# A change to a kernel

A Trainium2 kernel in raw Bass. Each change is traced through the code before it is run; then its result is given, and at the end why.

## The inputs

From the reference program:

~~~python
kernel_name = 'mk_prb_d1_jaxref_r4_c64dc7'
_drawn_inputs = setup_inputs
def setup_inputs(seed: int=0):
    np.random.seed(seed)
    _w = jnp.asarray
    def _L0_attn_setup():
        import jax, jax.numpy as jnp
        import numpy as np
        DIM = 256
        EPS = 1e-05
        def _layernorm(x, w, b):
            mu = jnp.mean(x, axis=-1, keepdims=True)
            var = jnp.mean(jnp.square(x - mu), axis=-1, keepdims=True)
            return (x - mu) * jax.lax.rsqrt(var + EPS) * w + b
        key = jax.random.key(seed)
        ks = jax.random.split(key, 7)
        C = DIM
        x = jax.random.normal(ks[0], (4, 1024, C), dtype=jnp.float32)
        norm_w = jnp.ones((C,), dtype=jnp.float32)
        norm_b = jnp.zeros((C,), dtype=jnp.float32)
        s = 1.0 / np.sqrt(C)
        qkv_w = jax.random.uniform(ks[1], (3 * C, C), dtype=jnp.float32, minval=-s, maxval=s)
        qkv_b = jax.random.uniform(ks[2], (3 * C,), dtype=jnp.float32, minval=-s, maxval=s)
        proj_w = jax.random.uniform(ks[3], (C, C), dtype=jnp.float32, minval=-s, maxval=s)
        proj_b = jax.random.uniform(ks[4], (C,), dtype=jnp.float32, minval=-s, maxval=s)
        return {'x': x, 'norm_w': norm_w, 'norm_b': norm_b, 'qkv_w': qkv_w, 'qkv_b': qkv_b, 'proj_w': proj_w, 'proj_b': proj_b}
    _L0_attn_in = _L0_attn_setup()
    def _L0_ffn_setup():
        import jax, jax.numpy as jnp
        import numpy as np
        B, S, D, H, E = (8, 512, 256, 1024, 16)
        key = jax.random.key(seed)
        ks = jax.random.split(key, 4)
        sd = 1.0 / np.sqrt(D).astype(np.float32)
        sh = 1.0 / np.sqrt(H).astype(np.float32)
        return {'x': jax.random.normal(ks[0], (B, S, D), jnp.float32), 'Wg': jax.random.normal(ks[1], (D, E), jnp.float32) * sd, 'bg': jnp.zeros((E,), jnp.float32), 'W1': jax.random.normal(ks[2], (E, D, H), jnp.float32) * sd, 'b1': jnp.zeros((E, H), jnp.float32), 'W2': jax.random.normal(ks[3], (E, H, D), jnp.float32) * sh, 'b2': jnp.zeros((E, D), jnp.float32)}
    _L0_ffn_in = _L0_ffn_setup()
    _d = {'L0_attn_x': _L0_attn_in['x'], 'L0_attn_norm_w': _L0_attn_in['norm_w'], 'L0_attn_norm_b': _L0_attn_in['norm_b'], 'L0_attn_qkv_w': _L0_attn_in['qkv_w'], 'L0_attn_qkv_b': _L0_attn_in['qkv_b'], 'L0_attn_proj_w': _L0_attn_in['proj_w'], 'L0_attn_proj_b': _L0_attn_in['proj_b'], 'L0_ffn_Wg': _L0_ffn_in['Wg'], 'L0_ffn_bg': _L0_ffn_in['bg'], 'L0_ffn_W1': _L0_ffn_in['W1'], 'L0_ffn_b1': _L0_ffn_in['b1'], 'L0_ffn_W2': _L0_ffn_in['W2'], 'L0_ffn_b2': _L0_ffn_in['b2']}
    _x0 = _d['L0_attn_x']
    _d['L0_attn_x'] = jax.random.normal(jax.random.fold_in(jax.random.key(seed), 1), (4, 2048, 256), dtype=_x0.dtype)
    del _x0
    return _d
def setup_inputs(seed=0):
    import zlib
    import numpy as np
    out = dict(_drawn_inputs(seed))
    spreads = {'L0_attn_norm_w': (1.0, 0.2),
     'L0_attn_norm_b': (0.0, 0.1),
     'L0_ffn_bg': (0.0, 0.8),
     'L0_ffn_b1': (0.0, 0.8),
     'L0_ffn_b2': (0.0, 2.0)}
    factors = {'L0_attn_proj_b': 50.537, 'L0_ffn_Wg': 6.164, 'L0_ffn_W1': 7.359, 'L0_ffn_W2': 6.08}
    for name, (base, spread) in spreads.items():
        noise = np.random.default_rng([zlib.crc32(name.encode()), seed]).standard_normal(out[name].shape)
        drawn = base * np.exp(spread * noise) if base else spread * noise
        out[name] = jnp.asarray(drawn.astype(out[name].dtype))
    for name, factor in factors.items():
        out[name] = (out[name] * factor).astype(out[name].dtype)
    return out
~~~

## The kernel

This version passes the check below. Parts that the changes do not touch are left out, as marked.

~~~python
from contextlib import ExitStack
import concourse.bass as bass
from concourse import mybir
from concourse.alu_op_type import AluOpType as ALU
ACT = mybir.ActivationFunctionType
F32 = mybir.dt.float32
F32R = mybir.dt.float32r
U32 = mybir.dt.uint32
AX = mybir.AxisListType.X
P = 128
NB = 4
T = 2048
C = 256
KC = C // P
J = T // P
PAIRS = J // 2
E = 16
H = 1024
HC = H // P
NTOK = NB * T
CAP = -(-NTOK // E)
S = CAP // P
EPS = 1e-5
# ... lines 24 to 29 stand in the diff
    xrows = x.rearrange("b t c -> (b t) c")
    orows = out.rearrange("b t c -> (b t) c")
    xb = x.rearrange("b (p j) c -> b p j c", j=J)
    ob = out.rearrange("b (p j) c -> b p j c", j=J)
    with ExitStack() as ctx:
        def sb(name, shape, dt=F32, stack=None):
            return (stack or ctx).enter_context(nc.sbuf_tensor(name, shape, dt))
        def sem(name):
            return ctx.enter_context(nc.semaphore(name))
        def two(name, shape, dt=F32, stack=None):
            return [sb(f"{name}{q}", shape, dt, stack) for q in range(2)]
        bank = [ctx.enter_context(nc.psum_tensor(f"bank{n}", [P, 512], F32)) for n in range(8)]
        tr_ps, g_ps, lg_ps, o_ps = bank[0:2], bank[2:4], bank[4:6], bank[6:8]
        h_ps, y_ps, xt_ps = bank[0:4], bank[4:6], bank[6:8]
        ident = sb("ident", [P, P])
        tri = sb("tri", [P, P])
        ones = sb("ones", [P, P])
# ... lines 47 to 51 left out
        wp = sb("wp", [P, KC, C])
        wpT = sb("wpT", [P, KC, C])
# ... lines 54 to 57 left out
        bp = sb("bp", [P, C])
        AT = sb("AT", [P, KC, C + 1])
        Acol = sb("Acol", [P, KC])
        Alast = sb("Alast", [P, 1])
        Bm = sb("Bm", [P, KC, C])
# ... lines 63 to 75 stand in the diff
        stds = two("stds", [P, 2, J])
        var2 = two("var2", [P, 2, J])
# ... lines 78 to 85 stand in the diff
        key = sb("key", [P, J, E])
        onehot = sb("onehot", [P, E, J])
# ... lines 88 to 91 left out
        dst = two("dst", [P, J], U32)
        meta = two("meta", [P, J, META])
# ... lines 94 to 98 left out
        ids = sb("ids", [P, E * S], U32)
        idx_x = two("idx_x", [P, S], U32)
# ... lines 101 to 124 stand in the diff
        consts_made = sem("consts_made")
        attn_w_loaded = sem("attn_w_loaded")
        router_w_loaded = sem("router_w_loaded")
        x_loaded = [[sem(f"x_loaded{q}{h}") for h in range(2)] for q in range(2)]
        table_zeroed = sem("table_zeroed")
# ... lines 130 to 132 left out
        w_hi_ready = sem("w_hi_ready")
        w_lo_ready = sem("w_lo_ready")
# ... lines 135 to 147 stand in the diff
        exp_ready = sem("exp_ready")
        count_ready = sem("count_ready")
        prefix_done = sem("prefix_done")
        chain_done = sem("chain_done")
        chain_saved = sem("chain_saved")
        meta_ready = sem("meta_ready")
        meta_scattered = [sem(f"meta_scattered{q}") for q in range(2)]
        o_done = sem("o_done")
        o_summed = sem("o_summed")
        o_stored = [sem(f"o_stored{q}") for q in range(2)]
# ... lines 158 to 160 left out
        gate_passed = sem("gate_passed")
# ... lines 162 to 174 left out
        def weight_piece(q, n):
# ... lines 176 to 178 left out
            return w2[:, ks, :], w2_hi[q][:, ks, :], w2_lo[q][:, ks, :]
        block = ctx.enter_context(nc.Block())
        @block.sync
        def _(sp):
# ... lines 183 to 190 stand in the diff
            sp.dma_start(nw[:], norm_w.rearrange("(a c) -> a c", a=1).to_broadcast([P, C])).then_inc(attn_w_loaded, 16)
            sp.dma_start(nb_[:], norm_b.rearrange("(a c) -> a c", a=1).to_broadcast([P, C])).then_inc(attn_w_loaded, 16)
            with nc.allow_non_contiguous_dma(reason="768 bias values, one by one on their partitions"):
# ... lines 194 to 199 stand in the diff
            sp.dma_start(table.rearrange("(p r) m -> p (r m)", p=P), zeros[:]).then_inc(table_zeroed, 16)
            def load_weights(e):
                sp.dma_start(w1[:], W1[bass.ds(e, 1)].rearrange("a (k p) h -> p (a k) h", p=P)).then_inc(w1_loaded, 16)
                sp.dma_start(w2[:], W2[bass.ds(e, 1)].rearrange("a (k p) c -> p (a k) c", p=P)).then_inc(w2_loaded, 16)
            def load_bias(e, q):
                sp.dma_start(b2b[q][:], b2[bass.ds(e, 1)].to_broadcast([P, C])).then_inc(b2_loaded[q], 16)
            load_weights(0)
            load_bias(0, 0)
            load_bias(1, 1)
            for b in range(NB):
# ... lines 210 to 216 stand in the diff
                    load_x(b + 2)
            sp.wait_ge(w_lo_ready, PIECES)
            load_weights(1)
            with sp.Fori(1, E // 2) as i:
                for q in range(2):
                    sp.wait_ge(w_lo_ready, PIECES * 2 * i + PIECES * q)
                    load_weights(2 * i + q)
                    sp.wait_ge(res_ready, 2 * i - 1 + q)
                    load_bias(2 * i + q, q)
            for q in range(2):
                sp.wait_ge(res_stored[q], E // 2 * S * 16)
        @block.gpsimd
        def _(pool):
# ... lines 230 to 237 stand in the diff
                           allow_small_or_imprecise_dtypes=True).then_inc(consts_made, 1)
            pool.wait_ge(consts_made, 7)
            nc.gpsimd.affine_select(out=ident[:], in_=ones[:], compare_op=ALU.is_equal, fill=0.0, base=0,
                                    pattern=[[-1, P]], channel_multiplier=1).then_inc(consts_made, 1)
# ... lines 242 to 255 stand in the diff
            slots = rec[:].rearrange("p (n m) -> p n m", m=META)
            nc.gpsimd.tensor_scalar(idf[:, 0, :], slots[:, :, 0], 0.0, SKIP, ALU.is_equal, ALU.mult).then_inc(ids_ready, 1)
            nc.gpsimd.tensor_scalar(idf[:, 1, :], slots[:, :, 0], 1.0, None, ALU.subtract).then_inc(ids_ready, 1)
            pool.wait_ge(ids_ready, 2)
            nc.gpsimd.tensor_tensor(idf[:, 2, :], idf[:, 0, :], idf[:, 1, :], ALU.add).then_inc(ids_ready, 1)
            pool.wait_ge(ids_ready, 3)
# ... lines 262 to 273 stand in the diff
                wait_for(idx_copied, base + copied[0], gates)
            def gather_x(e, q, base=0, gates=0):
                take_index(idx_x[q], e, base, gates)
                for s in range(S):
                    nc.gpsimd.indirect_dma_start(
                        out=xg[q][:, s, :], out_offset=None, in_=xrows,
                        in_offset=bass.IndirectOffsetOnAxis(ap=idx_x[q][:, s:s + 1], axis=0),
                        bounds_check=NTOK - 1, oob_is_err=False).then_inc(xg_loaded[q], 16)
# ... lines 282 to 318 left out
        def _(pe):
# ... lines 320 to 333 left out
            for mc in range(KC):
                for oc in range(KC):
                    mm(bank[4][:, mc:mc + 1], wqkv[:, oc, mc * P:(mc + 1) * P], wqkv[:, KC + oc, C:C + 1],
                       start=(oc == 0), stop=(oc == KC - 1))
# ... lines 338 to 344 stand in the diff
                       start=(oc == 0), stop=(oc == KC - 1))
            for oc in range(KC):
# ... lines 347 to 382 stand in the diff
                           start=(k == 0), stop=(k == KC - 1))
                for k in range(KC):
                    last = mm(pb[:, 0:C], G[:, k, C:C + 1].to_broadcast([P, P]), Bm[:, k, :],
# ... lines 386 to 392 stand in the diff
                           start=(k == 0), stop=(k == KC - 1))
                for k in range(KC):
                    last = mm(pb[:, 0:C], AT[:, k, C:C + 1].to_broadcast([P, P]), Tm[:, k, :],
                              start=(k == 0), stop=(k == KC - 1))
# ... lines 397 to 439 stand in the diff
            def xn_transposes(e, q):
                pe.wait_ge(xn_ready, e + 1)
                for c in range(KC):
                    for s in range(S):
                        last = nc.tensor.transpose(xt_ps[c][:, s * P:(s + 1) * P],
                                                   xn[q][:, s, c * P:(c + 1) * P], ident[:])
# ... lines 446 to 452 stand in the diff
                        pe.wait_ge(h_hi_ready, HC * e + n - 3)
                    cols = slice(n * P, (n + 1) * P)
                    for c in range(KC):
                        mm(h_ps[n % 4][:], w1_hi[q][:, c, cols], xnT_hi[:, c, :], start=(c == 0), stop=False)
                        mm(h_ps[n % 4][:], w1_hi[q][:, c, cols], xnT_lo[:, c, :], start=False, stop=False)
                        last = mm(h_ps[n % 4][:], w1_lo[q][:, c, cols], xnT_hi[:, c, :], start=False, stop=(c == KC - 1))
# ... lines 459 to 464 stand in the diff
                    rows = slice(s * P, (s + 1) * P)
                    y = y_ps[s // 2][:, s % 2 * C:(s % 2 + 1) * C]
                    for n in range(HC):
                        if s == 0:
                            pe.wait_ge(h_lo_ready, HC * e + n + 3)
                        mm(y, hT_hi[:, n, rows], w2_hi[q][:, n, :], start=(n == 0), stop=False)
                        mm(y, hT_hi[:, n, rows], w2_lo[q][:, n, :], start=False, stop=False)
                        last = mm(y, hT_lo[:, n, rows], w2_hi[q][:, n, :], start=False, stop=(n == HC - 1))
                    if s % 2 == 1:
                        last.then_inc(y_done, 1)
            pe.wait_ge(o_summed, NB * PAIRS)
            xn_transposes(0, 0)
            with pe.Fori(0, E // 2 - 1) as i:
                expert(i, 0)
                expert(i, 1)
            expert(E // 2 - 1, 0)
# ... lines 481 to 506 stand in the diff
            act.dma_start(rec[:].rearrange("p (e m) -> p e m", e=E),
                          table.rearrange("(e p s) m -> p e (s m)", e=E, s=S)).then_inc(rec_loaded, 16)
            def round_weights(e, q, pieces):
                for n in pieces:
# ... lines 511 to 513 left out
                    nc.scalar.activation(hi, raw, ACT.Copy).then_inc(w_hi_ready, 1)
            def round_xnT(e):
                for c in range(KC):
                    act.wait_ge(xt_done, 2 * e + c + 1)
                    nc.scalar.activation(xnT_hi[:, c, :], xt_ps[c][:], ACT.Copy).then_inc(xnT_hi_ready, 1)
            def hidden(e):
                for n in range(HC):
                    act.wait_ge(h_done, HC * e + n + 1)
                    act.wait_ge(h_lo_ready, HC * e + n + 1)
# ... lines 523 to 528 stand in the diff
                act.wait_ge(o_stored[q], NB // 2 * 32)
            with act.Fori(0, E // 2 - 1) as i:
# ... lines 531 to 539 left out
        def _(dve):
# ... lines 541 to 543 left out
            def link(op):
                op.then_inc(dve_chain, 1)
                at[0] += 1
                dve.wait_ge(dve_chain, start[0] + at[0])
            dve.wait_ge(attn_w_loaded, 96)
            for o in range(6):
                link(v.tensor_tensor_reduce(L[:].rearrange("p j e -> p (j e)"), wqkv[:, o, 0:C], nb_[:], 1.0, 0.0,
                                            ALU.mult, ALU.add, dots[:, o:o + 1]))
            v.tensor_tensor(wqkv[:, :, 0:C], wqkv[:, :, 0:C], nw[:].rearrange("p (a c) -> p a c", a=1).to_broadcast([P, 6, C]),
                            ALU.mult)
# ... lines 554 to 603 stand in the diff
                return ap.rearrange("p (a e) -> p a e", a=1).to_broadcast([P, J, E])
            def route_1(b, q):
                dve.wait_ge(logits_done, b + 1)
                link(v.tensor_tensor(key[:], lg_ps[q][:, 0:J * E].rearrange("p (j e) -> p j e", e=E), over_e(s2[q][:]), ALU.mult))
                link(v.tensor_tensor(L[:], key[:], over_j(bgb[:]), ALU.add))
                link(v.tensor_reduce(r1[:, 0, :], L[:], AX, ALU.max))
                v.tensor_tensor(D[:], L[:], over_e(r1[:, 0, :]), ALU.subtract).then_inc(shifted_ready, 1)
# ... lines 611 to 619 left out
            def route_2(b, q):
# ... lines 621 to 628 left out
                v.tensor_copy(meta[q][:, :, 1], mean[q][:])
                v.tensor_copy(meta[q][:, :, 2], rstd[q][:, 0, :])
                dve.wait_ge(exp_ready, b + 1)
# ... lines 632 to 696 stand in the diff
            v.memset(s1[:, 6, :], 0.0).then_inc(y_free, 2)
            v.memset(s1[:, 7, :], 0.0).then_inc(h_lo_ready, 2)
            def record(e, s, m):
                return rec[:, bass.ds((e * S + s) * META + m, 1)]
            def normalise_rows(i, q, e):
                dve.wait_ge(xg_loaded[q], 16 * S * (i + 1))
                for s in range(S):
                    last = v.tensor_scalar(xn[q][:, s, :], xg[q][:, s, :], record(e, s, 1), record(e, s, 2),
# ... lines 705 to 708 left out
            def low_weights(e, q, pieces):
                for n in pieces:
                    raw, hi, lo = weight_piece(q, n)
                    dve.wait_ge(w_hi_ready, PIECES * e + n + 1)
                    low(lo, raw, hi).then_inc(w_lo_ready, 1)
# ... lines 714 to 720 left out
            def expert(i, q, last_one=False):
# ... lines 722 to 730 left out
                for s in range(S):
                    last = v.scalar_tensor_tensor(res[q][:, s, :], b2b[q][:], record(e, s, 3), res[q][:, s, :],
# ... lines 733 to 736 left out
                for s in range(S):
                    if s % 2 == 0:
                        dve.wait_ge(y_done, 2 * e + s // 2 + 1)
                    last = v.scalar_tensor_tensor(res[q][:, s, :], y_ps[s // 2][:, s % 2 * C:(s % 2 + 1) * C],
                                                  record(e, s, 3), res[q][:, s, :], ALU.mult, ALU.add)
                    if s == 1:
                        last.then_inc(y_free, 1)
# ... lines 744 to 752 stand in the diff
            at[0] = 0
            with dve.Fori(0, E // 2 - 1) as i:
# ... lines 755 to 764 left out
def kernel(**inputs):
# ... lines 766 to 770 left out
    for name in _INS:
        a = np.ascontiguousarray(inputs[name])
        arrays[f"in_{name}"] = a
        args.append(nc.dram_tensor(f"in_{name}", a.shape, mybir.dt.from_np(a.dtype), kind="ExternalInput").ap())
# ... lines 775 to 778 left out
~~~

## The check

Each version is built for the chip and then run in the instruction-level simulator with its race detector on. The run must end, and the outputs must be finite and agree with the reference within bounds. A version can fail by a data race, a semaphore race, a deadlock, NaN or inf, wrong values, a read of memory that it has not written, or a refusal by the build. The simulator fills memory that was never written with NaN and refuses most reads of bytes that still belong to an earlier tile.

## Change 1, to the kernel above

~~~diff
--- before.py
+++ after.py
@@ -24,6 +24,7 @@
 ZW = C + 2
 SKIP = 2.0 * NTOK
 PIECES = 4
+HALVES = (slice(0, J // 2), slice(J // 2, J))
 META = 4
 def program(nc, x, norm_w, norm_b, qkv_w, qkv_b, proj_w, proj_b, Wg, bg, W1, b1, W2, b2, out):
     table = nc.dram_tensor("slot_records", (E * CAP, META), F32).ap()
@@ -63,13 +64,17 @@
         Blast = sb("Blast", [P, C])
         Bsum = sb("Bsum", [P, C])
         wg = sb("wg", [P, KC, E])
+        wg_hi = sb("wg_hi", [P, KC, E], F32R)
+        wg_lo = sb("wg_lo", [P, KC, E], F32R)
         bgb = sb("bgb", [P, E])
         b1rows = sb("b1rows", [P, P])
         b1T = sb("b1T", [P, E * HC])
         G = sb("G", [P, KC, C + 1])
         Tm = sb("Tm", [P, KC, C])
         Tlast = sb("Tlast", [P, C])
-        M = two("M", [P, KC, C])
+        M = wp
+        M_hi = two("M_hi", [P, KC, C], F32R)
+        M_lo = two("M_lo", [P, KC, C], F32R)
         cb = two("cb", [P, C])
         st = sb("st", [P, J, 6])
         s1 = sb("s1", [P, 8, J])
@@ -78,8 +83,7 @@
         mean = two("mean", [P, J])
         rstd = two("rstd", [P, 2, J])
         s2 = two("s2", [P, J])
-        rp1 = two("rp1", [P, J])
-        nmr = two("nmr", [P, J])
+        back = two("back", [P, J])
         L = sb("L", [P, J, E])
         D = sb("D", [P, J, E])
         Ex = sb("Ex", [P, J, E])
@@ -101,24 +105,25 @@
         idx_o = two("idx_o", [P, S], U32)
         gate = sb("gate", [P, 2])
         xg = two("xg", [P, S, C])
-        w1_hi = [sb("w1_hi0", [P, KC, H], F32R)]
-        w1_lo = [sb("w1_lo0", [P, KC, H], F32R)]
-        w2_hi = [sb("w2_hi0", [P, HC, C], F32R)]
-        w2_lo = [sb("w2_lo0", [P, HC, C], F32R)]
         early = ctx.enter_context(ExitStack())
-        xs = two("xs", [P, J, C], stack=early)
-        z = two("z", [P, J, ZW], stack=early)
-        zT = two("zT", [P, KC, T], stack=early)
-        osb = [t[:, :, 0:C] for t in z]
+        z_hi = sb("z_hi", [P, J, ZW], F32R, early)
+        z_lo = sb("z_lo", [P, J, ZW], F32R, early)
+        xz = two("xz", [P, J, C], stack=early)
+        zT = two("zT", [P, 2, KC, T], F32R, early)
         early.close()
+        w1_hi, w1_lo, w2_hi, w2_lo = [], [], [], []
+        def split_weights(q):
+            w1_hi.append(sb(f"w1_hi{q}", [P, KC, H], F32R))
+            w1_lo.append(sb(f"w1_lo{q}", [P, KC, H], F32R))
+            w2_hi.append(sb(f"w2_hi{q}", [P, HC, C], F32R))
+            w2_lo.append(sb(f"w2_lo{q}", [P, HC, C], F32R))
+        split_weights(0)
+        sb("pad", [P, 2 * J * (ZW - C)])
+        split_weights(1)
         xn = two("xn", [P, S, C])
         xnT_hi = sb("xnT_hi", [P, KC, CAP], F32R)
         xnT_lo = sb("xnT_lo", [P, KC, CAP], F32R)
         hT_hi = sb("hT_hi", [P, HC, CAP], F32R)
-        w1_hi.append(sb("w1_hi1", [P, KC, H], F32R))
-        w1_lo.append(sb("w1_lo1", [P, KC, H], F32R))
-        w2_hi.append(sb("w2_hi1", [P, HC, C], F32R))
-        w2_lo.append(sb("w2_lo1", [P, HC, C], F32R))
         res = two("res", [P, S, C])
         relu = two("relu", [P, CAP])
         hT_lo = sb("hT_lo", [P, HC, CAP], F32R)
@@ -135,13 +140,16 @@
         b1_loaded = sem("b1_loaded")
         setup_pe = sem("setup_pe")
         setup_dve = sem("setup_dve")
+        setup_act = sem("setup_act")
         dve_chain = sem("dve_chain")
         var_ready = sem("var_ready")
         std_ready = sem("std_ready")
         z_ready = sem("z_ready")
+        z_hi_ready = sem("z_hi_ready")
+        z_lo_ready = sem("z_lo_ready")
+        z_used = sem("z_used")
         tr_done = sem("tr_done")
         zT_ready = sem("zT_ready")
-        g_done = sem("g_done")
         g_saved = sem("g_saved")
         logits_done = sem("logits_done")
         shifted_ready = sem("shifted_ready")
@@ -183,8 +191,7 @@
             def load_x(b):
                 for h in range(2):
                     js = slice(h * J // 2, (h + 1) * J // 2)
-                    sp.dma_start(xs[b % 2][:, js, :], xb[b, :, js, :]).then_inc(x_loaded[b % 2][h], 16)
-            load_x(0)
+                    sp.dma_start(xz[b % 2][:, js, :], xb[b, :, js, :]).then_inc(x_loaded[b % 2][h], 16)
             sp.dma_start(wg[:], Wg.rearrange("(k p) e -> p k e", p=P)).then_inc(router_w_loaded, 16)
             sp.dma_start(bgb[:], bg.rearrange("(a e) -> a e", a=1).to_broadcast([P, E])).then_inc(router_w_loaded, 16)
             sp.dma_start(wqkv[:, :, 0:C], qkv_w.rearrange("(k p) c -> p k c", p=P)).then_inc(attn_w_loaded, 16)
@@ -194,6 +201,7 @@
                 sp.dma_start(qkvb[:], qkv_b.rearrange("(k p) -> p k", p=P)).then_inc(attn_w_loaded, 16)
             sp.dma_start(wp[:], proj_w.rearrange("(k p) c -> p k c", p=P)).then_inc(attn_w_loaded, 16)
             sp.dma_start(bp[:], proj_b.rearrange("(a c) -> a c", a=1).to_broadcast([P, C])).then_inc(attn_w_loaded, 16)
+            load_x(0)
             sp.dma_start(b1rows[:], b1.rearrange("e (k p) -> (e k) p", p=P)).then_inc(b1_loaded, 16)
             load_x(1)
             sp.wait_ge(consts_made, 1)
@@ -210,7 +218,7 @@
                 for h in range(2):
                     sp.wait_ge(o_summed, PAIRS * b + PAIRS // 2 * (h + 1))
                     js = slice(h * J // 2, (h + 1) * J // 2)
-                    sp.dma_start(ob[b, :, js, :], osb[b % 2][:, js, :]).then_inc(o_stored[b % 2], 16)
+                    sp.dma_start(ob[b, :, js, :], xz[b % 2][:, js, :]).then_inc(o_stored[b % 2], 16)
                 if b + 2 < NB:
                     sp.wait_ge(o_stored[b % 2], 32 * (b // 2 + 1))
                     sp.wait_ge(meta_scattered[b % 2], 16 * J * (b // 2 + 1))
@@ -230,8 +238,8 @@
             nc.gpsimd.memset(zeros[:], 0.0).then_inc(consts_made, 1)
             nc.gpsimd.memset(ones[:], 1.0).then_inc(consts_made, 1)
             nc.gpsimd.memset(scan_mask[:], 1.0).then_inc(consts_made, 1)
-            nc.gpsimd.memset(z[0][:, :, C:ZW], 1.0).then_inc(consts_made, 1)
-            nc.gpsimd.memset(z[1][:, :, C:ZW], 1.0).then_inc(consts_made, 1)
+            nc.gpsimd.memset(z_hi[:, :, C:ZW].bitcast(F32), 1.0).then_inc(consts_made, 1)
+            nc.gpsimd.memset(z_lo[:, :, C:ZW].bitcast(F32), 0.0).then_inc(consts_made, 1)
             nc.gpsimd.iota(rev[:], pattern=[[-1, E]], base=E, channel_multiplier=0,
                            allow_small_or_imprecise_dtypes=True).then_inc(consts_made, 1)
             nc.gpsimd.iota(token1[:], pattern=[[T, NB], [1, J]], base=1, channel_multiplier=J,
@@ -242,14 +250,32 @@
             nc.gpsimd.affine_select(out=tri[:], in_=ones[:], compare_op=ALU.is_gt, fill=0.0, base=0,
                                     pattern=[[1, P]], channel_multiplier=-1).then_inc(consts_made, 1)
             nc.gpsimd.memset(scan_mask[:, :, 0:1], 0.0).then_inc(consts_made, 1)
-            pool.wait_ge(table_zeroed, 16)
-            for b in range(NB):
-                pool.wait_ge(meta_ready, b + 1)
+            passed = [0]
+            def wait_for(semaphore, value, gates=0):
+                pool.wait_ge(gate_passed, gates + passed[0])
+                pool.wait_ge(semaphore, value)
+                nc.gpsimd.tensor_tensor(gate[:], ones[:, 0:2], ones[:, 0:2], ALU.add).then_inc(gate_passed, 1)
+                passed[0] += 1
+            def low_z(b, q):
+                for k in range(PAIRS):
+                    js = slice(2 * k, 2 * k + 2)
+                    pool.wait_ge(z_hi_ready, PAIRS * b + k + 1)
+                    nc.gpsimd.tensor_tensor(z_lo[:, js, 0:C], xz[q][:, js, :], z_hi[:, js, 0:C].bitcast(F32),
+                                            ALU.subtract).then_inc(z_lo_ready, 1)
+            def scatter_records(b, q, gates):
+                wait_for(meta_ready, b + 1, gates)
                 for j in range(J):
                     nc.gpsimd.indirect_dma_start(
-                        out=table, out_offset=bass.IndirectOffsetOnAxis(ap=dst[b % 2][:, j:j + 1], axis=0),
-                        in_=meta[b % 2][:, j, :], in_offset=None, bounds_check=E * CAP - 1,
-                        oob_is_err=False).then_inc(meta_scattered[b % 2], 16)
+                        out=table, out_offset=bass.IndirectOffsetOnAxis(ap=dst[q][:, j:j + 1], axis=0),
+                        in_=meta[q][:, j, :], in_offset=None, bounds_check=E * CAP - 1,
+                        oob_is_err=False).then_inc(meta_scattered[q], 16)
+            pool.wait_ge(table_zeroed, 16)
+            with pool.Fori(0, NB // 2) as i:
+                low_z(2 * i, 0)
+                low_z(2 * i + 1, 1)
+                scatter_records(2 * i, 0, 2 * i)
+                scatter_records(2 * i + 1, 1, 2 * i)
+            passed[0] = NB
             for q in range(2):
                 nc.gpsimd.memset(xg[q][:], 0.0).then_inc(idx_copied, 1)
             pool.wait_ge(rec_loaded, 16)
@@ -262,12 +288,6 @@
             nc.gpsimd.tensor_copy(ids[:], idf[:, 2, :]).then_inc(ids_ready, 1)
             pool.wait_ge(ids_ready, 4)
             copied = [2]
-            passed = [0]
-            def wait_for(semaphore, value, gates=0):
-                pool.wait_ge(gate_passed, gates + passed[0])
-                pool.wait_ge(semaphore, value)
-                nc.gpsimd.tensor_tensor(gate[:], ones[:, 0:2], ones[:, 0:2], ALU.add).then_inc(gate_passed, 1)
-                passed[0] += 1
             def take_index(to, e, base, gates):
                 copied[0] += 1
                 nc.gpsimd.tensor_copy(to[:], ids[:, bass.ds(e * S, S)]).then_inc(idx_copied, 1)
@@ -338,7 +358,7 @@
             for oc in range(KC):
                 mm(bank[4][:, KC:KC + 1], wqkv[:, oc, C:C + 1].to_broadcast([P, P]), wqkv[:, KC + oc, C:C + 1],
                    start=(oc == 0), stop=(oc == KC - 1))
-            pe.wait_ge(setup_dve, 2)
+            pe.wait_ge(setup_act, 2)
             for kc in range(KC):
                 for oc in range(KC):
                     mm(bank[5][:, kc * C:(kc + 1) * C], wqkv[:, 2 * KC + oc, kc * P:(kc + 1) * P], wpT[:, oc, :],
@@ -347,36 +367,42 @@
                 last = mm(bank[6][:, 0:C], wqkv[:, 2 * KC + oc, C:C + 1].to_broadcast([P, P]), wpT[:, oc, :],
                           start=(oc == 0), stop=(oc == KC - 1))
             last.then_inc(setup_pe, 1)
-            pe.wait_ge(setup_dve, 3)
-            pe.wait_ge(router_w_loaded, 32)
-            def transposes(q, k):
-                for u in range(2):
+            pe.wait_ge(setup_act, 10)
+            pe.wait_ge(setup_dve, 2)
+            def transposes(j):
+                for h, part in enumerate((z_hi, z_lo)):
                     for c in range(KC):
-                        last = nc.tensor.transpose(tr_ps[k % 2][:, (c * 2 + u) * P:(c * 2 + u + 1) * P],
-                                                   z[q][:, 2 * k + u, c * P:(c + 1) * P], ident[:])
+                        last = nc.tensor.transpose(tr_ps[j % 2][:, (h * KC + c) * P:(h * KC + c + 1) * P],
+                                                   part[:, j, c * P:(c + 1) * P].bitcast(F32), ident[:])
                 last.then_inc(tr_done, 1)
-            def gram(q, k):
-                for u in range(2):
-                    j = 2 * k + u
-                    for c in range(KC):
-                        last = mm(g_ps[c][:, 0:C + 1], z[q][:, j, c * P:(c + 1) * P], z[q][:, j, 0:C + 1],
-                                  start=(j == 0), stop=(j == J - 1))
-                if k == PAIRS - 1:
-                    last.then_inc(g_done, 1)
-            def logits(q, k):
-                for u in range(2):
-                    j = 2 * k + u
-                    for c in range(KC):
-                        last = mm(lg_ps[q][:, j * E:(j + 1) * E], zT[q][:, c, j * P:(j + 1) * P], wg[:, c, :],
-                                  start=(c == 0), stop=(c == KC - 1))
-                if k == PAIRS - 1:
+            def gram(j):
+                for c in range(KC):
+                    cols = slice(c * P, (c + 1) * P)
+                    right = slice(c * P, ZW)
+                    g = g_ps[c][:, right]
+                    mm(g, z_hi[:, j, cols], z_hi[:, j, right], start=(j == 0), stop=False)
+                    mm(g, z_hi[:, j, cols], z_lo[:, j, right], start=False, stop=False)
+                    last = mm(g, z_lo[:, j, cols], z_hi[:, j, right], start=False, stop=(j == J - 1))
+                if j % 2 == 1:
+                    last.then_inc(z_used, 1)
+            def logits(q, j):
+                tok = slice(j * P, (j + 1) * P)
+                lg = lg_ps[q][:, j * E:(j + 1) * E]
+                for c in range(KC):
+                    mm(lg, zT[q][:, 0, c, tok], wg_hi[:, c, :], start=(c == 0), stop=False)
+                    mm(lg, zT[q][:, 0, c, tok], wg_lo[:, c, :], start=False, stop=False)
+                    last = mm(lg, zT[q][:, 1, c, tok], wg_hi[:, c, :], start=False, stop=(c == KC - 1))
+                if j == J - 1:
                     last.then_inc(logits_done, 1)
             def prefix(q, b):
                 pe.wait_ge(count_ready, b + 1)
                 mm(lg_ps[q][:, J * E:J * E + E], tri[:], count[:, :, J - 1], start=True, stop=False)
                 mm(lg_ps[q][:, J * E:J * E + E], ones[:], total[q][:], start=False, stop=True).then_inc(prefix_done, 1)
+            def chain_g(pb, b):
+                pe.wait_ge(g_saved, b + 2)
+                nc.tensor.transpose(pb[:, C:C + P], G[:, 0, P:C], ident[:]).then_inc(chain_done, 1)
             def chain_t(pa, pb, b):
-                pe.wait_ge(g_saved, b + 2)
+                pe.wait_ge(chain_saved, 3 * b + 1)
                 for c in range(KC):
                     for k in range(KC):
                         mm(pa[:, c * C:(c + 1) * C], G[:, k, c * P:(c + 1) * P], Bm[:, k, :],
@@ -386,7 +412,7 @@
                               start=(k == 0), stop=(k == KC - 1))
                 last.then_inc(chain_done, 1)
             def chain_m(pa, pb, b):
-                pe.wait_ge(chain_saved, 2 * b + 1)
+                pe.wait_ge(chain_saved, 3 * b + 2)
                 for c in range(KC):
                     for k in range(KC):
                         mm(pa[:, c * C:(c + 1) * C], AT[:, k, c * P:(c + 1) * P], Tm[:, k, :],
@@ -397,43 +423,51 @@
                 last.then_inc(chain_done, 1)
             def out_pair(q, k):
                 for u in range(2):
-                    j = 2 * k + u
+                    tok = slice((2 * k + u) * P, (2 * k + u + 1) * P)
+                    o = o_ps[k % 2][:, u * C:(u + 1) * C]
                     for c in range(KC):
-                        last = mm(o_ps[k % 2][:, u * C:(u + 1) * C], zT[q][:, c, j * P:(j + 1) * P], M[q][:, c, :],
-                                  start=(c == 0), stop=(c == KC - 1))
+                        mm(o, zT[q][:, 0, c, tok], M_hi[q][:, c, :], start=(c == 0), stop=False)
+                        mm(o, zT[q][:, 0, c, tok], M_lo[q][:, c, :], start=False, stop=False)
+                        last = mm(o, zT[q][:, 1, c, tok], M_hi[q][:, c, :], start=False, stop=(c == KC - 1))
                 last.then_inc(o_done, 1)
             with pe.Fori(0, NB // 2) as i:
                 for q in range(2):
                     b = 2 * i + q
-                    pe.wait_ge(z_ready, PAIRS * b + 1)
-                    transposes(q, 0)
-                    for k in range(PAIRS):
-                        if k + 1 < PAIRS:
-                            pe.wait_ge(z_ready, PAIRS * b + k + 2)
-                            transposes(q, k + 1)
-                        if k == 0:
+                    pe.wait_ge(z_lo_ready, PAIRS * b + 1)
+                    transposes(0)
+                    for j in range(J):
+                        if j + 1 < J:
+                            if j % 2 == 1:
+                                pe.wait_ge(z_lo_ready, PAIRS * b + (j + 1) // 2 + 1)
+                            transposes(j + 1)
+                        if j == 0:
                             pe.wait_ge(g_saved, b + 1)
-                        gram(q, k)
-                        pe.wait_ge(zT_ready, PAIRS * b + k + 1)
-                        logits(q, k)
-                        if q == 1 and k == 1:
-                            chain_t(o_ps[0], o_ps[1], 2 * i)
-                        if q == 1 and k == 3:
-                            prefix(0, 2 * i)
-                        if q == 1 and k == 4:
-                            chain_m(o_ps[0], o_ps[1], 2 * i)
-                pe.wait_ge(chain_saved, 4 * i + 2)
+                        gram(j)
+                        pe.wait_ge(zT_ready, J * b + j + 1)
+                        logits(q, j)
+                        if q == 1:
+                            if j == 1:
+                                chain_g(o_ps[1], 2 * i)
+                            if j == 3:
+                                chain_t(o_ps[0], o_ps[1], 2 * i)
+                            if j == 7:
+                                prefix(0, 2 * i)
+                            if j == 10:
+                                chain_m(o_ps[0], o_ps[1], 2 * i)
+                pe.wait_ge(chain_saved, 6 * i + 3)
                 for k in range(PAIRS):
                     if k >= 2:
                         pe.wait_ge(o_summed, PAIRS * 2 * i + k - 1)
                     out_pair(0, k)
                     if k == 0:
+                        chain_g(tr_ps[1], 2 * i + 1)
+                    if k == 1:
                         chain_t(tr_ps[0], tr_ps[1], 2 * i + 1)
                     if k == 2:
                         prefix(1, 2 * i + 1)
-                    if k == 3:
+                    if k == 4:
                         chain_m(tr_ps[0], tr_ps[1], 2 * i + 1)
-                pe.wait_ge(chain_saved, 4 * i + 4)
+                pe.wait_ge(chain_saved, 6 * i + 6)
                 for k in range(PAIRS):
                     pe.wait_ge(o_summed, PAIRS * (2 * i + 1) + k - 1)
                     out_pair(1, k)
@@ -446,7 +480,7 @@
                     last.then_inc(xt_done, 1)
             def expert(i, q, last_one=False):
                 e = 2 * i + q
-                pe.wait_ge(w_lo_ready, PIECES * (e + 1))
+                pe.wait_ge(w_lo_ready, PIECES * e + PIECES // 2)
                 pe.wait_ge(xnT_lo_ready, 2 * e + 2)
                 for n in range(HC):
                     if n >= 4:
@@ -459,6 +493,7 @@
                     last.then_inc(h_done, 1)
                 if not last_one:
                     xn_transposes(e + 1, 1 - q)
+                pe.wait_ge(w_lo_ready, PIECES * e + PIECES)
                 for s in range(S):
                     if s % 2 == 0:
                         pe.wait_ge(y_free, 2 * e + s // 2 + 1)
@@ -481,26 +516,49 @@
             expert(E // 2 - 1, 1, last_one=True)
         @block.scalar
         def _(act):
-            def roots(q, b):
-                act.wait_ge(var_ready, b + 1)
-                nc.scalar.activation(stds[q][:], var2[q][:], ACT.Sqrt).then_inc(std_ready, 1)
-            def save_zT(q, b, k):
-                act.wait_ge(tr_done, PAIRS * b + k + 1)
-                nc.scalar.activation(zT[q][:, :, 2 * k * P:(2 * k + 2) * P],
-                                     tr_ps[k % 2][:].rearrange("p (c t) -> p c t", c=KC), ACT.Copy).then_inc(zT_ready, 1)
+            act.wait_ge(setup_pe, 1)
+            nc.scalar.activation(wpT[:].rearrange("p a c -> p (a c)"), bank[0][:], ACT.Copy).then_inc(setup_act, 1)
+            nc.scalar.activation(b1T[:], bank[1][:, 0:P], ACT.Copy).then_inc(setup_act, 1)
+            act.wait_ge(setup_pe, 2)
+            scale = float(C) ** -0.5
+            for kc in range(KC):
+                nc.scalar.activation(AT[:, kc, :], bank[2 + kc][:, 0:C + 1], ACT.Copy, scale=scale).then_inc(setup_act, 1)
+            nc.scalar.activation(Acol[:], bank[4][:, 0:KC], ACT.Copy, scale=scale).then_inc(setup_act, 1)
+            nc.scalar.activation(Alast[:], bank[4][:, KC:KC + 1], ACT.Copy, scale=scale).then_inc(setup_act, 1)
+            nc.scalar.activation(Bsum[:], bank[6][:, 0:C], ACT.Copy, scale=float(T)).then_inc(setup_act, 1)
+            nc.scalar.activation(Blast[:], bank[6][:, 0:C], ACT.Copy).then_inc(setup_act, 1)
+            nc.scalar.activation(Bm[:].rearrange("p k c -> p (k c)"), bank[5][:], ACT.Copy).then_inc(setup_act, 1)
+            def roots(q, n, js):
+                act.wait_ge(var_ready, n)
+                nc.scalar.activation(stds[q][:, :, js], var2[q][:, :, js], ACT.Sqrt).then_inc(std_ready, 1)
+            def round_z(q, b, k):
+                act.wait_ge(z_used, PAIRS * b + k + 1)
+                act.wait_ge(z_ready, PAIRS * b + k + 1)
+                nc.scalar.activation(z_hi[:, 2 * k:2 * k + 2, 0:C], xz[q][:, 2 * k:2 * k + 2, :],
+                                     ACT.Copy).then_inc(z_hi_ready, 1)
+            def save_zT(q, b, j):
+                act.wait_ge(tr_done, J * b + j + 1)
+                nc.scalar.activation(zT[q][:, :, :, j * P:(j + 1) * P],
+                                     tr_ps[j % 2][:].rearrange("p (h c t) -> p h c t", h=2, c=KC), ACT.Copy).then_inc(zT_ready, 1)
             def exps(b):
                 act.wait_ge(shifted_ready, b + 1)
                 nc.scalar.activation(Ex[:], D[:], ACT.Exp).then_inc(exp_ready, 1)
             with act.Fori(0, NB // 2) as i:
-                roots(0, 2 * i)
-                for k in range(PAIRS):
-                    if k == 3:
-                        roots(1, 2 * i + 1)
-                    save_zT(0, 2 * i, k)
-                for k in range(PAIRS):
-                    save_zT(1, 2 * i + 1, k)
-                    if k == 2:
-                        exps(2 * i)
+                roots(0, 3 * i + 1, HALVES[0])
+                roots(0, 3 * i + 2, HALVES[1])
+                for q in range(2):
+                    b = 2 * i + q
+                    round_z(q, b, 0)
+                    round_z(q, b, 1)
+                    for k in range(PAIRS):
+                        if q == 0 and k == 3:
+                            roots(1, 3 * i + 3, slice(0, J))
+                        if q == 1 and k == 3:
+                            exps(2 * i)
+                        save_zT(q, b, 2 * k)
+                        save_zT(q, b, 2 * k + 1)
+                        if k + 2 < PAIRS:
+                            round_z(q, b, k + 2)
                 exps(2 * i + 1)
             for q in range(2):
                 act.wait_ge(meta_scattered[q], NB // 2 * J * 16)
@@ -523,6 +581,7 @@
                     bias = b1T[:, bass.ds(e * HC + n, 1)]
                     nc.scalar.activation(relu[n % 2][:], h_ps[n % 4][:], ACT.Relu, bias=bias)
                     nc.scalar.activation(hT_hi[:, n, :], h_ps[n % 4][:], ACT.Relu, bias=bias).then_inc(h_hi_ready, 1)
+            act.wait_ge(z_used, PAIRS * (NB + 1))
             round_weights(0, 0, range(PIECES))
             round_xnT(0)
             for q in range(2):
@@ -554,50 +613,39 @@
             link(v.memset(wqkv[:, :, C:ZW], 0.0))
             v.memset(total[0][:], 0.0)
             v.tensor_tensor(wqkv[:, :, C], dots[:], qkvb[:], ALU.add).then_inc(setup_dve, 1)
-            dve.wait_ge(setup_pe, 1)
-            link(v.tensor_copy(wpT[:].rearrange("p a c -> p (a c)"), bank[0][:]))
-            v.tensor_copy(b1T[:], bank[1][:, 0:P]).then_inc(setup_dve, 1)
-            dve.wait_ge(setup_pe, 2)
-            scale = float(C) ** -0.5
-            for kc in range(KC):
-                v.tensor_scalar(AT[:, kc, :], bank[2 + kc][:, 0:C + 1], scale, None, ALU.mult)
-            v.tensor_scalar(Acol[:], bank[4][:, 0:KC], scale, None, ALU.mult)
-            v.tensor_scalar(Alast[:], bank[4][:, KC:KC + 1], scale, None, ALU.mult)
-            v.tensor_scalar(Bsum[:], bank[6][:, 0:C], float(T), None, ALU.mult)
-            v.tensor_copy(Blast[:], bank[6][:, 0:C])
-            link(v.tensor_copy(Bm[:].rearrange("p k c -> p (k c)"), bank[5][:]))
+            dve.wait_ge(router_w_loaded, 32)
+            link(v.tensor_copy(wg_hi[:], wg[:]))
+            v.tensor_tensor(wg_lo[:], wg[:], wg_hi[:].bitcast(F32), ALU.subtract).then_inc(setup_dve, 1)
+            v.memset(s1[:, 6, :], 0.0).then_inc(g_saved, 1)
+            v.memset(s1[:, 7, :], 0.0).then_inc(z_used, PAIRS)
             dve.wait_ge(consts_made, 10)
-            dve.wait_ge(router_w_loaded, 32)
-            v.memset(s1[:, 7, :], 0.0).then_inc(setup_dve, 1)
-            v.memset(s1[:, 6, :], 0.0).then_inc(g_saved, 1)
-            def stats(i, q):
-                for j in range(J):
-                    if j % (J // 2) == 0:
-                        dve.wait_ge(x_loaded[q][j // (J // 2)], 16 * i + 16)
-                    last = v.bn_stats(st[:, j, :], xs[q][:, j, :])
+            def stats(i, q, h):
+                dve.wait_ge(x_loaded[q][h], 16 * i + 16)
+                for j in range(h * J // 2, (h + 1) * J // 2):
+                    last = v.bn_stats(st[:, j, :], xz[q][:, j, :])
                 link(last)
-                me, mo, ve, vo = st[:, :, 1], st[:, :, 4], st[:, :, 2], st[:, :, 5]
-                v.tensor_tensor(s1[:, 0, :], me, mo, ALU.add)
-                v.tensor_tensor(s1[:, 1, :], me, mo, ALU.subtract)
-                link(v.tensor_tensor(s1[:, 2, :], ve, vo, ALU.add))
-                v.tensor_scalar(mean[q][:], s1[:, 0, :], 0.5, None, ALU.mult)
-                v.tensor_tensor(s1[:, 3, :], s1[:, 1, :], s1[:, 1, :], ALU.mult)
-                link(v.tensor_scalar(s1[:, 4, :], s1[:, 2, :], 1.0 / C, None, ALU.mult))
-                link(v.scalar_tensor_tensor(s1[:, 5, :], s1[:, 3, :], 0.25, s1[:, 4, :], ALU.mult, ALU.add))
-                link(v.tensor_scalar(var2[q][:, 0, :], s1[:, 5, :], EPS, None, ALU.add))
-                v.scalar_tensor_tensor(var2[q][:, 1, :], var2[q][:, 0, :], EPS, s1[:, 5, :],
+            def variances(q, js):
+                me, mo, ve, vo = st[:, js, 1], st[:, js, 4], st[:, js, 2], st[:, js, 5]
+                v.tensor_tensor(s1[:, 0, js], me, mo, ALU.add)
+                v.tensor_tensor(s1[:, 1, js], me, mo, ALU.subtract)
+                link(v.tensor_tensor(s1[:, 2, js], ve, vo, ALU.add))
+                v.tensor_scalar(mean[q][:, js], s1[:, 0, js], 0.5, None, ALU.mult)
+                v.tensor_tensor(s1[:, 3, js], s1[:, 1, js], s1[:, 1, js], ALU.mult)
+                link(v.tensor_scalar(s1[:, 4, js], s1[:, 2, js], 1.0 / C, None, ALU.mult))
+                link(v.scalar_tensor_tensor(s1[:, 5, js], s1[:, 3, js], 0.25, s1[:, 4, js], ALU.mult, ALU.add))
+                link(v.tensor_scalar(var2[q][:, 0, js], s1[:, 5, js], EPS, None, ALU.add))
+                v.scalar_tensor_tensor(var2[q][:, 1, js], var2[q][:, 0, js], EPS, s1[:, 5, js],
                                        ALU.mult, ALU.add).then_inc(var_ready, 1)
-            def normalise(b, q):
-                dve.wait_ge(std_ready, b + 1)
-                link(v.reciprocal(rstd[q][:], stds[q][:]))
-                for k in range(PAIRS):
-                    for j in (2 * k, 2 * k + 1):
-                        last = v.tensor_scalar(z[q][:, j, 0:C], xs[q][:, j, :], mean[q][:, j:j + 1],
-                                               rstd[q][:, 1, j:j + 1], ALU.subtract, ALU.mult)
-                    last.then_inc(z_ready, 1)
-                v.tensor_tensor(s2[q][:], stds[q][:, 1, :], rstd[q][:, 0, :], ALU.mult)
-                v.tensor_scalar(rp1[q][:], rstd[q][:, 0, :], 1.0, None, ALU.add)
-                link(v.scalar_tensor_tensor(nmr[q][:], mean[q][:], -1.0, rstd[q][:, 0, :], ALU.mult, ALU.mult))
+            def normalise(q, n, js):
+                dve.wait_ge(std_ready, n)
+                link(v.reciprocal(rstd[q][:, :, js], stds[q][:, :, js]))
+                for j in range(js.start, js.stop):
+                    last = v.tensor_scalar(xz[q][:, j, :], xz[q][:, j, :], mean[q][:, j:j + 1],
+                                           rstd[q][:, 1, j:j + 1], ALU.subtract, ALU.mult)
+                    if j % 2 == 1:
+                        last.then_inc(z_ready, 1)
+                link(v.tensor_tensor(s2[q][:, js], stds[q][:, 1, js], rstd[q][:, 0, js], ALU.mult))
+                link(v.tensor_tensor(back[q][:, js], stds[q][:, 1, js], s2[q][:, js], ALU.add))
             def over_e(ap):
                 return ap.rearrange("p (j a) -> p j a", a=1).to_broadcast([P, J, E])
             def over_j(ap):
@@ -632,65 +680,78 @@
                 link(v.tensor_reduce(r1[:, 6, :], Ex[:], AX, ALU.add))
                 v.reciprocal(meta[q][:, :, 3], r1[:, 6, :]).then_inc(meta_ready, 1)
             def save_gram(b):
-                dve.wait_ge(g_done, b + 1)
+                dve.wait_ge(z_used, PAIRS * b + 2 * PAIRS)
                 v.tensor_copy(G[:, 0, :], g_ps[0][:, 0:C + 1])
-                v.tensor_copy(G[:, 1, :], g_ps[1][:, 0:C + 1]).then_inc(g_saved, 1)
-                dve.wait_ge(g_saved, b + 2)
+                v.tensor_copy(G[:, 1, P:C + 1], g_ps[1][:, P:C + 1]).then_inc(g_saved, 1)
+            def save_mirror(pb, b):
+                dve.wait_ge(chain_done, 3 * b + 1)
+                v.tensor_copy(G[:, 1, 0:P], pb[:, C:C + P]).then_inc(chain_saved, 1)
             def save_t(pa, pb, b):
-                dve.wait_ge(chain_done, 2 * b + 1)
+                dve.wait_ge(chain_done, 3 * b + 2)
                 v.scalar_tensor_tensor(Tlast[:], pb[:, 0:C], 1.0, Bsum[:], ALU.mult, ALU.add)
                 for c in range(KC):
                     last = v.scalar_tensor_tensor(Tm[:, c, :], Blast[:], G[:, c, C:C + 1], pa[:, c * C:(c + 1) * C],
                                                   ALU.mult, ALU.add)
                 last.then_inc(chain_saved, 1)
-                dve.wait_ge(chain_saved, 2 * b + 1)
+                dve.wait_ge(chain_saved, 3 * b + 2)
             def save_m(pa, pb, b, q):
-                dve.wait_ge(chain_done, 2 * b + 2)
-                for c in range(KC):
-                    v.scalar_tensor_tensor(M[q][:, c, :], Tlast[:], Acol[:, c:c + 1], pa[:, c * C:(c + 1) * C],
+                dve.wait_ge(chain_done, 3 * b + 3)
+                for c in range(KC):
+                    v.scalar_tensor_tensor(M[:, c, :], Tlast[:], Acol[:, c:c + 1], pa[:, c * C:(c + 1) * C],
                                            ALU.mult, ALU.add)
                 link(v.scalar_tensor_tensor(cb[q][:], Tlast[:], Alast[:, 0:1], pb[:, 0:C], ALU.mult, ALU.add))
-                v.tensor_tensor(cb[q][:], cb[q][:], bp[:], ALU.add).then_inc(chain_saved, 1)
-                dve.wait_ge(chain_saved, 2 * b + 2)
-            def sum_pair(i, b, q, k):
+                v.tensor_tensor(cb[q][:], cb[q][:], bp[:], ALU.add)
+                link(v.tensor_copy(M_hi[q][:], M[:]))
+                v.tensor_tensor(M_lo[q][:], M[:], M_hi[q][:].bitcast(F32), ALU.subtract).then_inc(chain_saved, 1)
+                dve.wait_ge(chain_saved, 3 * b + 3)
+            def sum_pair(b, q, k):
                 for u in range(2):
                     j = 2 * k + u
-                    last = v.scalar_tensor_tensor(osb[q][:, j, :], xs[q][:, j, :], rp1[q][:, j:j + 1], cb[q][:],
+                    last = v.scalar_tensor_tensor(xz[q][:, j, :], xz[q][:, j, :], back[q][:, j:j + 1], cb[q][:],
                                                   ALU.mult, ALU.add)
                 link(last)
                 dve.wait_ge(o_done, PAIRS * b + k + 1)
                 for u in range(2):
                     j = 2 * k + u
-                    last = v.scalar_tensor_tensor(osb[q][:, j, :], o_ps[k % 2][:, u * C:(u + 1) * C], nmr[q][:, j:j + 1],
-                                                  osb[q][:, j, :], ALU.add, ALU.add)
+                    last = v.scalar_tensor_tensor(xz[q][:, j, :], o_ps[k % 2][:, u * C:(u + 1) * C], mean[q][:, j:j + 1],
+                                                  xz[q][:, j, :], ALU.add, ALU.add)
                 last.then_inc(o_summed, 1)
-            BODY = 56
+            BODY = 69
             before = at[0]
             at[0] = 0
             with dve.Fori(0, NB // 2) as i:
                 start[0] = i * BODY + before
-                stats(i, 0)
-                normalise(2 * i, 0)
-                stats(i, 1)
-                normalise(2 * i + 1, 1)
+                stats(i, 0, 0)
+                variances(0, HALVES[0])
+                stats(i, 0, 1)
+                normalise(0, 3 * i + 1, HALVES[0])
+                variances(0, HALVES[1])
+                normalise(0, 3 * i + 2, HALVES[1])
+                stats(i, 1, 0)
+                stats(i, 1, 1)
+                variances(1, slice(0, J))
+                normalise(1, 3 * i + 3, slice(0, J))
                 save_gram(2 * i)
+                save_mirror(o_ps[1], 2 * i)
                 route_1(2 * i, 0)
                 save_t(o_ps[0], o_ps[1], 2 * i)
                 route_2(2 * i, 0)
                 save_m(o_ps[0], o_ps[1], 2 * i, 0)
                 save_gram(2 * i + 1)
-                sum_pair(i, 2 * i, 0, 0)
+                sum_pair(2 * i, 0, 0)
+                save_mirror(tr_ps[1], 2 * i + 1)
                 route_1(2 * i + 1, 1)
+                sum_pair(2 * i, 0, 1)
                 save_t(tr_ps[0], tr_ps[1], 2 * i + 1)
-                for k in (1, 2):
-                    sum_pair(i, 2 * i, 0, k)
+                sum_pair(2 * i, 0, 2)
                 route_2(2 * i + 1, 1)
-                sum_pair(i, 2 * i, 0, 3)
+                sum_pair(2 * i, 0, 3)
+                sum_pair(2 * i, 0, 4)
                 save_m(tr_ps[0], tr_ps[1], 2 * i + 1, 1)
-                for k in range(4, PAIRS):
-                    sum_pair(i, 2 * i, 0, k)
+                for k in range(5, PAIRS):
+                    sum_pair(2 * i, 0, k)
                 for k in range(PAIRS):
-                    sum_pair(i, 2 * i + 1, 1, k)
+                    sum_pair(2 * i + 1, 1, k)
             assert at[0] == BODY, at[0]
             start[0] = before + (NB // 2) * BODY
             at[0] = 0
@@ -744,9 +805,10 @@
                 last.then_inc(y_free, 1)
                 dve.wait_ge(y_free, 2 * e + 4)
                 v.memset(s1[:, 6, :], 0.0).then_inc(res_ready, 1)
-            low_weights(0, 0, range(PIECES))
             normalise_rows(0, 0, 0)
+            low_weights(0, 0, range(0, PIECES // 2))
             low_xnT(0)
+            low_weights(0, 0, range(PIECES // 2, PIECES))
             for q in range(2):
                 dve.wait_ge(o_stored[q], NB // 2 * 32)
             base = start[0] + at[0]
~~~

### Trace

1. The hunks, in order.
 - `HALVES` is added.
 - `wg_hi`, `wg_lo`, `M_hi`, `M_lo` are new F32R buffers. `M` becomes `wp`, and `back` replaces `rp1` and `nmr`.
 - The early region becomes `z_hi`, `z_lo`, `xz`, `zT`, with both weight sets laid over it.
 - Semaphores `setup_act`, `z_hi_ready`, `z_lo_ready`, `z_used` are added and `g_done` is removed.
 - SP loads and stores `xz`, and `load_x(0)` moves later.
 - Pool sets the pad columns of `z_hi`/`z_lo`, gains `low_z`, and loops over batches.
 - PE waits on `setup_act`, takes `transposes`/`gram`/`logits` per j, and gains `chain_g`.
 - The expert's wait on `w_lo_ready` is split.
 - ACT takes over the set-up copies out of PSUM, `round_z`, and per-j `save_zT`.
 - DVE loses the set-up copies, splits stats, normalises in place, saves a mirror, and has `BODY = 69`.

2. Space. Before: 32768 bytes of first-set weights outside, plus early 32768 (`xs`) + 33024 (`z`) + 32768 (`zT`) = 131328. After: 16512·2 + 16384·2 + 32768·2 = 131328. Elsewhere `M` gave up 4096 bytes, `M_hi`/`M_lo` take 8192, the `wg` pair takes 256, and one `[P, J]` pair goes (−128). Growth is about 4 KiB. The full total has left-out lines, so it cannot be formed.

3. Overlay. A weight set is 4·8192 = 32768 bytes and `pad` is 64·4 = 256, so set 1 begins at 33024, exactly where `xz` begins. Set 0 covers `z_hi`/`z_lo`. Is it written too early? ACT waits `z_used >= PAIRS * (NB + 1)` = 40, which is 8 from the memset plus 32 from PE: every gram. Set 1 follows the `o_stored` waits. `xn` onward takes 8 + 8 + 16 + 8 + 4 + 16 = 60 KiB, inside the 64 KiB of `zT`. The overlay closes.

4. Is the builder's own assert on `BODY` met? The old body: stats 5·2, normalise 2·2, sum_pair 16, save_m 1·2, so the routes hold 56 − 32 = 24. The new body: stats 1·4, variances 4·3 = 12, normalise 3·3 = 9, sum_pair 16, save_m 2·2 = 4, routes 24. The sum is 69, and the assert holds.

5. `z_used` traffic. The DVE memset adds 8. `round_z` for b = 0, k = 0 waits 1; for b = 1, k = 3 it waits 12, reached when PE has used pair 3 of batch 0 (8 + 4). For b = 3, k = 7 it waits 32, which is 8 + 24. Can PE increments meet a wait meant for DVE's? PE's first increment follows `z_lo_ready`, which follows `z_hi_ready`, which follows ACT's wait on DVE's 8. They are ordered.

6. Pool constants: the two pad memsets keep the count at 7 before `wait_ge(consts_made, 7)`. `ident`, `tri` and the scan mask bring it to 10. PE's read of the pad columns lies behind DVE's wait for 10, through `z_ready`, `z_hi_ready` and `z_lo_ready`. Ordered.

7. Set-up hand-over. DVE's `setup_dve` now gives 1 (`wqkv[:, :, C]`) and 2 (`wg_lo`). PE's `wait_ge(setup_dve, 2)` is met, since `router_w_loaded` reaches 32 from two DMAs and DVE stops for nothing else first.

8. `setup_act` is a new name, so every increment of it must be an added line. Counting the ACT program: `wpT` gives 1 and `b1T` gives 2. PE's `pe.wait_ge(setup_act, 2)` passes, PE fills banks 5 and 6, and `last.then_inc(setup_pe, 1)` brings `setup_pe` to 2. ACT then runs `for kc in range(KC)` with KC = 2: `AT` gives 3 and 4. `Acol` gives 5, `Alast` 6, `Bsum` 7, `Blast` 8, `Bm` 9. No other added line increments it.

9. PE then executes `pe.wait_ge(setup_act, 10)`. Could the tenth come from elsewhere? `b1T` is one activation, not a loop. The set-up is outside `act.Fori`, so it runs once. Left-out lines are common to both versions, and the earlier version does not define `setup_act`. No increment has a step above 1. The value stays at 9.

10. What follows. PE is held before `with pe.Fori(0, NB // 2)`, so `tr_done` is never raised. ACT passes its first `roots` and `round_z(0, 0, 0)`, `round_z(0, 0, 1)`, then stops in `save_zT` on `tr_done >= 1`. Pool finishes pairs 0 and 1 of `low_z` and waits on `z_hi_ready >= 3`.

11. DVE runs stats and the first batch's normalise, then needs `std_ready >= 3`; ACT's third `roots` sits behind `save_zT` of pairs 0 to 2, so DVE stops too. SP waits on `o_summed`. No engine can raise what another waits for.

12. Does another failure come before the stop? In-place normalise of `xz` follows the linked statistics and the `std_ready` trip through ACT. `mean` is written before later links. `back` reads `s2` after a link. ACT reads banks 0 and 1 after `setup_pe` 1, and banks 2 to 6 after `setup_pe` 2, after which PE is held. No race is seen there. The Trainium skill says SP and ACT DMAs share engines without completion order, but each load here has its own semaphore count per half buffer.

13. Remaining places. `chain_g` transposes `G[:, 0, P:C]` and `save_mirror` copies the result into the missing block `G[:, 1, 0:P]`; hi·hi + hi·lo + lo·hi is symmetric, so the mirror is valid. `chain_saved` rises by 3 a batch, matching `6 * i + 3` and `6 * i + 6`. The residual holds: `back` = std·(1 + 1/std'-type factor) in z with `mean` added afterwards. These parts are consistent but, the computing of `back` apart, are not reached.

14. Weighing: the 9-against-10 count holds on every schedule and stops PE before any main-loop work. The forecast is that the version hangs, with all engines waiting behind `setup_act`.

Verdict before the run: it deadlocks (chance of passing: 2 in 100).

### Result

The version deadlocked.

~~~text
DeadlockException: Deadlock detected!
simulate(): machine quiescent with 8 timeline(s) still parked — deadlock:
  The program has branches, so an instruction said to be still to come may never run.
  Core 0: PE is stuck at I-643 (EventSemaphore, just after kernel.py:367): setup_act (Sem117) is 9 and must be >= 10. Everything found on this core that adds to it has run; ACT I-2381 (Activation, kernel.py:530) is the last in program order.
  Core 0: SP is stuck at I-72 (DMACopy, kernel.py:221): o_summed (Sem139) is 0 and must be >= 4. DVE I-3288 (TensorScalarPtr, kernel.py:716) would add 1, but comes 84 instructions after I-3136, where DVE is stuck; 15 more instructions would add to it.
  Core 0: ACT is stuck at I-2416 (Activation, kernel.py:541): tr_done (Sem125) is 0 and must be >= 1. PE I-659 (Matmult, kernel.py:375) would add 1, but comes 7 instructions after I-643, where PE is stuck; 31 more instructions would add to it.
  Core 0: DVE is stuck at I-3136 (Reciprocal, kernel.py:641): std_ready (Sem120) is 2 and must be >= 3. ACT I-2392 (Activation, kernel.py:533) adds 1 on each pass of its loop, and ACT is stuck in that loop at I-2416; 2 more instructions would add to it.
  Core 0: PL is stuck at I-177 (TensorTensor, kernel.py:263): z_hi_ready (Sem122) is 2 and must be >= 3. ACT I-2405 (Activation, kernel.py:537) adds 1 on each pass of its loop, and ACT is stuck in that loop at I-2416; 15 more instructions would add to it.
~~~

## Trying a fix

Steps 8 and 9 found this fault: PE is stuck just after kernel.py:367 with `setup_act` at 9 against 10, and the last ACT addition is done. The wait must ask for the nine increments the code makes, the ninth being `Bm`.

~~~diff
--- before.py
+++ after.py
@@ -368,5 +368,5 @@
                           start=(oc == 0), stop=(oc == KC - 1))
             last.then_inc(setup_pe, 1)
-            pe.wait_ge(setup_act, 10)
+            pe.wait_ge(setup_act, 9)
             pe.wait_ge(setup_dve, 2)
             def transposes(j):
~~~

Nine is the full count, so PE still waits for `AT`, `Acol`, `Alast`, `Bsum`, `Blast` and `Bm`, and for every set-up read of the banks, before the loop reuses them. The loop was never reached, so it may hide a fault: the mirror hand-over, the `z_used` counts, the Pool gates or the overlay. The printed counts for these close (`chain_saved` three a batch, `z_used` 40), but left-out users of `gates` keep some doubt. Chance of passing: 87 in 100.

The patched version passed the check.

The run confirms that nine is a total PE can wait for and that the counts, spaces and results pass the check; the patched version was not run on a chip. The patch cures the fault and gives up nothing. No run tested the mirror, the Pool gates or the overlay alone. "The loop was never reached" holds for PE only: ACT was stuck inside its own loop. No other place to mend shows.

## Why change 1 failed

The rule comes from the code: PE may wait on a semaphore only for a count that its increments can reach. Before the change DVE made these copies, and PE waited on `setup_dve` for 2 and then 3, counts that DVE's own set-up lines reached; `setup_act` did not exist.

A chip would hang too (not run): the semaphore can never reach 10, and the Trainium skill's page on debugging hangs names unsatisfiable semaphore waits as a usual cause.

The trace in hindsight. The forecast before the run was right. Steps 8 and 9 decided it, and steps 10 and 11 named the stops of ACT, Pool, DVE and SP.

Step 7 is false in "DVE stops for nothing else first": `dve.wait_ge(attn_w_loaded, 96)` and the chain waits come earlier, though they are satisfiable.

Step 12 is false in "each load here has its own semaphore count per half buffer": only the x loads do. `wg` and `bgb` share `router_w_loaded` and six other loads share `attn_w_loaded`, and the waits take the full 32 and 96.

Step 2 left the space total open because of left-out lines. The patched version differs in one number and passes, so the space fits, `BODY` holds, and in the simulator the overlay, mirror and `back` points of steps 3 and 13 bear out together.

To carry over. When a change moves set-up work to another engine under a new semaphore, add up every increment with its loop trip counts and compare the total with each wait constant.
